# A change to a kernel

A Trainium2 kernel in raw Bass for eight cores. Each change is traced through the code before it is run; then its result is given, and at the end why.

## The inputs

From the reference program:

~~~python
kernel_name = 'mk_vit_tower_d1_tok_img768_r4_cf57db'
~~~

The reference program's inputs, by name, type and shape, before any split over the cores:

~~~text
x: float32 [32, 96, 96, 3]
L0_tok_W: float32 [768, 192]
L0_tok_b: float32 [192]
L0_tok_emb_table: float32 [38, 192]
L0_attn_w_qkv: float32 [576, 192]
L0_attn_w_proj: float32 [192, 192]
L0_attn_b_proj: float32 [192]
L0_ffn_ln1_g: float32 [192]
L0_ffn_ln1_b: float32 [192]
L0_ffn_in_proj_w: float32 [576, 192]
L0_ffn_in_proj_b: float32 [576]
L0_ffn_out_proj_w: float32 [192, 192]
L0_ffn_out_proj_b: float32 [192]
L0_ffn_ln2_g: float32 [192]
L0_ffn_ln2_b: float32 [192]
L0_ffn_router_w: float32 [8, 192]
L0_ffn_router_b: float32 [8]
L0_ffn_w1: float32 [8, 192, 768]
L0_ffn_b1: float32 [8, 768]
L0_ffn_w2: float32 [8, 768, 192]
L0_ffn_b2: float32 [8, 192]
~~~

## The kernel

This version passes the check below. Parts that the changes do not touch are left out, as marked.

~~~python
from contextlib import ExitStack
import numpy as np
import concourse.bass as bass
from concourse import mybir
F32 = mybir.dt.float32
ALU = mybir.AluOpType
ACT = mybir.ActivationFunctionType
AX = mybir.AxisListType
CORES, IMAGES, GRID, PATCH, D = 8, 32, 6, 16, 192
OWN = IMAGES // CORES
OTHERS = IMAGES - OWN
NPATCH = GRID * GRID
TOK = NPATCH + 1
S = TOK + 1
PADS = 64 - TOK
PD = PATCH * PATCH * 3
PC = PD // 128
KB = D // 2
OT = 2
PER = OWN // OT
OR = PER * S
XT = 8
XR = OTHERS * NPATCH // XT
TILES = OT + XT
TILE_ROWS = [OR] * OT + [XR] * XT
OWN_COLS = OWN * S
COLS = OWN_COLS + OTHERS * NPATCH
H, DH = 12, 16
HU = 3
NU = H // HU
NG = NU // 2
R = HU * S
UW = 64
UNITS = IMAGES * NU
ITERS = 6
NP = H // 2
HP = 64 + S
ALPHA = float(min(np.roots([1.0, 7.0, 15.0, 13.0]).real))
BETA = 7.0 + ALPHA
SHIFT = 13.0 / ALPHA / BETA
STEP = 0.25 * ALPHA * BETA
GROUPS = 4
E, DFF = 8, 768
FC = DFF // 128
EU = E * FC
RING = 12
H_BANKS = 6
FIRST_BLOCK = 4
BLOCKS = [range(0, FIRST_BLOCK)] + [range(j, min(j + H_BANKS, EU)) for j in range(FIRST_BLOCK, EU, H_BANKS)]
KC = D // 64
SPREAD = 3
WARM_UP = 7
FILL = {(0, 9): 8, (0, 11): 10}
LATE = [(1, 11), (1, 12)]
EPS = 1e-5
SCALE = DH ** -0.5
ROOT = float(np.float32(np.sqrt(PADS)))
BIG = 3.0e38
CHUNK_TILES = 2
CHUNK_IMAGES = CHUNK_TILES * XR // NPATCH
CHUNKS = [(0, OWN, 0, OT)] + [(OWN + i * CHUNK_IMAGES, CHUNK_IMAGES, OT + i * CHUNK_TILES, CHUNK_TILES)
                              for i in range(XT // CHUNK_TILES)]
HALVES = 2
KEY_IMAGES = OWN + 2 * CHUNK_IMAGES
def key_image(img):
    return img if img < OWN else OWN + (img - OWN) % (2 * CHUNK_IMAGES)
HALF_ROWS = [slice(0, 64), slice(64, 128)]
BATCHES = [(0, OWN, g, 0) for g in range(NG)]
for chunk in range(1, len(CHUNKS)):
    first = CHUNKS[chunk][0]
    for i, n in ((0, OWN), (OWN, CHUNK_IMAGES - OWN)):
        BATCHES += [(first + i, n, g, chunk) for g in range(NG)]
def last_batch(chunk):
    return max(b for b, batch in enumerate(BATCHES) if batch[3] == chunk)
BATCH_UNITS = [n * HALVES for _, n, _, _ in BATCHES]
UNIT0 = [sum(BATCH_UNITS[:b]) for b in range(len(BATCHES))]
OWN_UNITS = OWN * NU
SUM_ROWS = HU * len(BATCHES)
SUM_COLS = max(BATCH_UNITS) * S
FIRST_SUM, LAST_SUM = 0, len(BATCHES) - 1
C_ID = 0
C_SHIFT = C_ID + 128
C_W = C_SHIFT + S
C_HEAD = C_W + 1
C_ONE = C_HEAD + HU
C_HALF = C_ONE + 128
C_STACK = C_HALF + 1
C_SEL = C_STACK + 64
C_COLS = C_SEL + 2 * SUM_ROWS - HU
def build(nc, pat_own, pat_oth, w_tok, pos, b_tok, consts, wqk1, wv1, wproj1, bproj1, wqk2, bq2, bk2, wv2, bv2,
          wproj2, bproj2, affine, affine2, router, b_router, w1, w2, b1, b2, pick, out):
    with ExitStack() as ctx:
        embedding = ExitStack()
        scoring = ExitStack()
        def sb(name, shape, stack=ctx):
            return stack.enter_context(nc.sbuf_tensor(f"{name}_sb", shape, F32))
        def sem(name):
            return ctx.enter_context(nc.semaphore(name))
        def sems(name, n):
            return [sem(f"{name}{i}") for i in range(n)]
        pt_own = sb("pt_own", [128, OT, PC, OR], embedding)
        pt_oth = sb("pt_oth", [128, XT, PC, XR], embedding)
        wtok = sb("wtok", [128, PC, D], embedding)
        posb = sb("posb", [128, 3, D], embedding)
        btok = sb("btok", [128, 3, D], embedding)
        embedding_end = nc.sbuf_base
        embedding.close()
        X = [sb(f"x_{s}", [128, NP, S]) for s in range(OWN)]
        V = [sb(f"v_{s}", [128, NP, S]) for s in range(OWN)]
        W = [sb(f"w_{s}", [128, NP, S]) for s in range(OWN)]
        gall = [sb(f"gall_{s}", [128, NP, S]) for s in range(OWN)]
        at = sb("at", [S, OWN, H, S])
        ht = sb("ht", [128, RING, OWN_COLS])
        cb = sb("cb", [128, E, OWN_COLS])
        if nc.sbuf_base < embedding_end:
            sb("embedding_rest", [128, (embedding_end - nc.sbuf_base) // 4])
        qm = sb("qm", [128, NG, IMAGES, HU, S], scoring)
        kt = sb("kt", [128, NG, KEY_IMAGES, HALVES, S], scoring)
        xt = sb("xt", [KB, 2, COLS], scoring)
        ex = sb("ex", [R, UNITS, S], scoring)
        scoring_end = nc.sbuf_base
        scoring.close()
        w2t = sb("w2t", [128, E, FC * D])
        nt = sb("nt", [KB, OT, NG, OR])
        h2 = sb("h2", [OR, OT, D])
        u = sb("u", [OR, OT, D])
        ub = sb("ub", [OR, OT, D])
        xp = sb("xp", [OR, OT, D])
        xd = sb("xd", [OR, OT, KC, 2, 64])
        hacc = sb("hacc", [OR, OT, D])
        stat2 = sb("stat2", [OR, OT, 6])
        mv2 = sb("mv2", [OR, OT, 2])
        ve2 = sb("ve2", [OR, OT])
        rs2 = sb("rs2", [OR, OT])
        xn2 = sb("xn2", [OR, OT, D])
        x2 = [sb("x2a", [KB, OWN_COLS]), sb("x2b", [KB, OWN_COLS])]
        qm2 = sb("qm2", [128, NG, OWN, HU, S])
        v2 = sb("v2", [S, OWN, NU * UW])
        ot = sb("ot", [128, OT, NG, OR])
        xm = sb("xm", [128, KC, OWN_COLS])
        lg = sb("lg", [OR, OT, 2 * E])
        top8 = sb("top8", [OR, OT, 8])
        top2 = sb("top2", [OR, OT, 8])
        lrep = sb("lrep", [OR, OT, 2 * E])
        chosen = sb("chosen", [OR, OT, E])
        pe8 = sb("pe8", [OR, OT, E])
        psel = sb("psel", [OR, OT, E])
        psum1 = sb("psum1", [OR, OT])
        pinv1 = sb("pinv1", [OR, OT])
        cmb = sb("cmb", [OR, OT, E])
        yt = sb("yt", [128, KC, OWN_COLS])
        outs = sb("outs", [OR, OT, D])
        ex2 = sb("ex2", [R, OT, 2 * GROUPS, TOK])
        mx2, zs2, rz2 = [sb(n, [R, OT, 2 * GROUPS]) for n in ("mx2", "zs2", "rz2")]
        if nc.sbuf_base < scoring_end:
            sb("scoring_rest", [128, (scoring_end - nc.sbuf_base) // 4])
        assert nc.sbuf_base >= scoring_end
        kt2 = sb("kt2", [128, NG, OWN, HALVES, S])
        cst = sb("cst", [128, C_COLS])
        ident = cst[:, C_ID:C_ID + 128]
        shift_eye = cst[0:HP, C_SHIFT:C_SHIFT + S]
        wcol = cst[0:R, C_W:C_W + 1]
        sel = [cst[0:R, C_SEL + SUM_ROWS - (b + 1) * HU:C_SEL + 2 * SUM_ROWS - (b + 1) * HU] for b in range(len(BATCHES))]
        head = [cst[:, C_HEAD + h:C_HEAD + h + 1] for h in range(HU)]
        minus_half = cst[:, C_HALF:C_HALF + 1]
        stack = cst[:, C_STACK:C_STACK + 64]
        ones = cst[:, C_ONE:C_ONE + R]
        w1t = sb("w1t", [128, E, FC // 2, KC, 128])
        cmbt = sb("cmbt", [128, OWN_COLS])
        wqk = [[sb(f"wqk{l}{k}", [KB, 2 * NG, 128]) for k in range(2)] for l in range(2)]
        wv = [[sb(f"wv{l}{k}", [KB, (D, NU * UW)[l]]) for k in range(2)] for l in range(2)]
        wproj = [sb(f"wproj{l}", [(KB, 128)[l], NG, D]) for l in range(2)]
        bproj = [sb(f"bproj{l}", [OR, D]) for l in range(2)]
        bq = sb("bq", [128, NG, HU])
        bk = sb("bk", [128, NG])
        bv = sb("bv", [S, NU * UW])
        aff = sb("aff", [KB, 4])
        aff2 = sb("aff2", [128, 2 * KC])
        wr = sb("wr", [64, KC, E])
        br = sb("br", [OR, E])
        b1t = sb("b1t", [128, E, FC])
        b2t = sb("b2t", [128, D])
        pickt = sb("pickt", [128, E, 128])
        hown = sb("hown", [OR, OT, D])
        hx = sb("hx", [XR, 2, D])
        xn = sb("xn", [128, 2, D])
        stats = sb("stats", [128, 2, 6])
        mv = sb("mv", [128, 2, 2])
        veps = sb("veps", [128, 2])
        rstd = sb("rstd", [128, 2])
        mx = sb("mx", [R, UNITS])
        zs = sb("zs", [R, UNITS])
        zr = sb("zr", [R, UNITS])
        rz = sb("rz", [R, UNITS])
        rowsum = sb("rowsum", [R, UNITS])
        an = sb("an", [R, OWN, NU, S])
        vs = sb("vs", [S, OWN, D])
        ubd = sb("ubd", [128, OWN, NP, 2 * DH])
        red = sb("red", [R, 2])
        diag, fin = sb("diag", [R, 2, R]), sb("fin", [R, 3])
        cinv = sb("cinv", [R, 1])
        idle = sb("idle", [128, 256])
        ps = ctx.enter_context(nc.psum_tensor("ps", [128, 8, 512], F32))
        bank = [ps[:, i, :] for i in range(8)]
        emb_bank, qk_bank, tr_bank, sc_bank, cs_bank = bank[0:2], bank[2:4], bank[4], bank[5:7], bank[7]
        at_bank = tr_bank, emb_bank[1]
        U_ORDER = [OWN - 1, *range(OWN - 1)]
        u_bank = [qk_bank[0], qk_bank[1], sc_bank[1], cs_bank]
        inv_bank = [bank[0], bank[1], bank[4], bank[5]]
        chain_bank = [bank[0:4], bank[4:8]]
        pair_bank = [ps[:, 2:4, :], ps[:, 6:8, :]]
        spread_bank = [bank[5], bank[6], bank[2]]
        h_bank, y_bank, out_bank = [bank[0], bank[1], bank[3], bank[4], bank[2], bank[5]], bank[7], [bank[4], bank[0]]
        tok_in, consts_in, pos_in = sems("tok_in", 2), sem("consts_in"), sem("pos_in")
        patches_in = sems("patches_in", OT + XT)
        qk1_in, attn1_in, attn2_in, moe_in, w1_in, w2_in = (sem("qk1_in"), sem("attn1_in"), sem("attn2_in"), sem("moe_in"),
                                                           sem("w1_in"), sem("w2_in"))
        out_done = sem("out_done")
        idle_ready = sem("idle_ready")
        pos_ready, zeroed, zeroed2, cls_done = sem("pos_ready"), sem("zeroed"), sem("zeroed2"), sem("cls_done")
        dve_step = sem("dve_step")
        var2_done, veps2_done, rstd2_done = sems("var2_done", OT), sems("veps2_done", OT), sems("rstd2_done", OT)
        var_done, veps_done, rstd_done = sem("var_done"), sem("veps_done"), sem("rstd_done")
        emb_ps, h_done, xn_done, xt_ps, xt_sb = sem("emb_ps"), sem("h_done"), sem("xn_done"), sem("xt_ps"), sem("xt_sb")
        qk_ps, qk_sb = sem("qk_ps"), sem("qk_sb")
        sc_ps, sub_done, exp_done, rz_done, en_done, cs_ps = (sem("sc_ps"), sem("sub_done"), sem("exp_done"), sem("rz_done"),
                                                              sem("en_done"), sem("cs_ps"))
        an_done, at_ps, at_sb, gram_ps, gram_sb = sem("an_done"), sem("at_ps"), sem("at_sb"), sem("gram_ps"), sem("gram_sb")
        v_ps, v_sb, u_ps, u_sb = sem("v_ps"), sem("v_sb"), sem("u_ps"), sem("u_sb")
        diag_done, spread_ps, cinv_done = sem("diag_done"), sem("spread_ps"), sem("cinv_done")
        x_done, half_ps, r_done, vw_done = (sems("x_done", OWN), sems("half_ps", OWN), sems("r_done", OWN),
                                            sems("vw_done", OWN))
        zeroed3 = sem("zeroed3")
        nt_ps, nt_sb, proj_ps = sem("nt_ps"), sem("nt_sb"), sem("proj_ps")
        hown_b, h2_done, u_done, ub_done, xn2_done = sem("hown_b"), sem("h2_done"), sem("u_done"), sem("ub_done"), sem("xn2_done")
        x2_ps, x2_sb, qk2_ps, qk2_sb0, qk2_sb1 = sem("x2_ps"), sem("x2_sb"), sem("qk2_ps"), sem("qk2_sb0"), sem("qk2_sb1")
        v2_ps, v2_sb = sems("v2_ps", OT), sem("v2_sb")
        sc2_ps, sub2_done, exp2_done, an2_done = sem("sc2_ps"), sem("sub2_done"), sem("exp2_done"), sem("an2_done")
        at2_ps, at2_sb, ot_ps, ot_sb, mix_ps = (sem("at2_ps"), sem("at2_sb"), sem("ot_ps"),
                                                          sem("ot_sb"), sem("mix_ps"))
        xp_done, xm_n, xm_ps, xm_sb, router_ps, lsh_done, pe8_done = (sem("xp_done"), sem("xm_n"), sem("xm_ps"), sem("xm_sb"),
                                                                      sem("router_ps"), sem("lsh_done"), sem("pe8_done"))
        cmb_done, cmbt_ps, cmbt_sb, cb_ps, cb_sb0, cb_sb1 = (sem("cmb_done"), sem("cmbt_ps"), sem("cmbt_sb"), sem("cb_ps"),
                                                             sem("cb_sb0"), sem("cb_sb1"))
        h_ps, gelu_done, hc_done, down_done, yt_sb, yo_ps, outs_done = (
            sem("h_ps"), sem("gelu_done"), sem("hc_done"), sem("down_done"), sem("yt_sb"), sem("yo_ps"),
            sem("outs_done"))
        hacc_done = sem("hacc_done")
        cmbt_zero = sem("cmbt_zero")
        block = ctx.enter_context(nc.Block())
        GROUP_PIECES = HALVES + HU
        QK_PIECES = NG * GROUP_PIECES
        class Steps:
            def __init__(self, eng, sem_):
                self.eng, self.sem, self.n = eng, sem_, 0
            def done(self, ins):
                self.n += 1
                ins.then_inc(self.sem, 1)
            def wait(self):
                self.eng.wait_ge(self.sem, self.n)
        def cols(i):
            return slice(i * OR, (i + 1) * OR) if i < OT else slice(OWN_COLS + (i - OT) * XR, OWN_COLS + (i - OT + 1) * XR)
        def wide(ap, n):
            return ap.unsqueeze(2).to_broadcast([ap.shape[0], ap.shape[1], n])
        def pairs(b):
            return b[0:HP, 0:NP * S].rearrange("p (a n) -> p a n", n=S)
        def images_of(t):
            return range(t * PER, (t + 1) * PER)
        def unit_view(b, n, w=S):
            return b[0:R, 0:n * w].rearrange("p (a n) -> p a n", n=w)
        PE_ORDER = ("E0 E1 E2 T0 E3 T1 Q0 T2 E4 T3 S0 Q1 E5 M0 M1 S1 T4 E6 S2 T5 M2 M3 Q2 E7 M4 M5 S3 T6 E8 S4 T7 M6 M7 "
                    "Q3 E9 S5 T8 M8 M9 S6 T9 M10 M11 Q4 A0 M12 A1 M13 S7 A2 A3 V0 S8 V1 G0 G1 M14 M15 M16 M17 G2 G3").split()
        DVE_ORDER = ("F0 F1 B0 F2 B1 F3 B2 B3 F4 S0 S1 B4 N0 N1 F5 S2 S3 B5 N2 N3 F6 S4 S5 B6 N4 N5 F7 S6 S7 B7 N6 N7 F8 S8 S9 "
                     "B8 N8 N9 F9 S10 S11 B9 N10 N11 S12 S13 A0 N12 N13 S14 S15 N14 N15 S16 S17 N16 N17 G0 G1").split()
        ACT_ORDER = ("T0 T1 Q0 T2 T3 X0 X1 Q1 T4 X2 X3 T5 X4 X5 Q2 T6 X6 X7 T7 X8 X9 Q3 T8 X10 X11 T9 X12 X13 Q4 A0 A1 X14 X15 "
                     "A2 A3 V0 X16 X17 V1").split()
        POOL_ORDER = "R0 R1 R2 R3 R4 C0 N0 N1 R5 N2 N3 R6 N4 N5 R7 N6 N7 R8 N8 N9 R9 N10 N11 N12 N13 N14 N15 N16 N17".split()
        LAG = 1
        SEQUENCE = []
# ... lines 280 to 284 left out
        def spread_copy(copy, i):
            n = min(SPREAD, E - i * SPREAD)
            return copy(cb[:, i * SPREAD:i * SPREAD + n, :],
                        spread_bank[i][:, 0:n * OWN_COLS].rearrange("p (e n) -> p e n", e=n))
        def run_sequence(inverse, chain):
            for kind, t, k in SEQUENCE:
                if kind == "I":
                    inverse(t, k)
                else:
                    chain(t, k)
        def run_experts(units, down, chain):
            for n, block_units in enumerate(BLOCKS):
                units(block_units)
                if n == 0:
                    chain(1, 11)
                    chain(1, 12)
                elif down:
                    down(BLOCKS[n - 1])
            if down:
                down(BLOCKS[-1])
        def run(order, steps):
            for step in order:
                steps[step[0]](int(step[1:]))
# ... lines 308 to 347 left out
        def _(pe):
            mm = nc.tensor.matmul
            def tr(dst, src, n):
                return nc.tensor.transpose(dst, src, ident[0:n, 0:n])
            def keep_busy(free_bank, n):
                for _ in range(n):
                    mm(free_bank[:, 0:128], idle[:, 0:128], idle[:, 0:128], start=True, stop=True)
            pe.wait_ge(idle_ready, 1)
            for b in (0, 1, 4, 5):
                mm(bank[b][:, 0:256], idle[:, 0:128], idle[:, :], start=True, stop=True)
            def embed(i):
                if i > 0:
                    pe.wait_ge(patches_in[i], 16)
                if i >= 2:
                    pe.wait_ge(h_done, i - 1)
                m = TILE_ROWS[i]
                for k in range(PC):
                    if i == 0 and k % (PC // 2) == 0:
                        pe.wait_ge(tok_in[k // (PC // 2)], 32)
                    src = pt_own[:, i, k, :] if i < OT else pt_oth[:, i - OT, k, :]
                    last = mm(emb_bank[i % 2][0:m, 0:D], src, wtok[:, k, :], start=(k == 0), stop=(k == PC - 1))
                last.then_inc(emb_ps, 1)
            def turn(i):
                if i == 0:
                    pe.wait_ge(consts_in, 16)
                pe.wait_ge(xn_done, i + 1)
                if i >= 1:
                    pe.wait_ge(xt_sb, i)
                m = TILE_ROWS[i]
                tr(tr_bank[0:KB, 0:m], xn[0:m, i % 2, 0:KB], m)
                tr(tr_bank[0:KB, 128:128 + m], xn[0:m, i % 2, KB:D], m).then_inc(xt_ps, 1)
# ... lines 379 to 404 left out
                        last = mm(sc_bank[g][0:R, c:c + HALVES * S], qm[:, g, img + i, :, :].rearrange("p h n -> p (h n)"),
                                  kt[:, g, key_image(img + i), :, :].rearrange("p k n -> p (k n)"), start=True, stop=True)
                    last.then_inc(sc_ps, 1)
            def sums(b):
                pe.wait_ge(en_done, b + 1)
                n = BATCH_UNITS[b]
                mm(cs_bank[0:SUM_ROWS, 0:n * S], sel[b], ex[:, UNIT0[b]:UNIT0[b] + n, :].rearrange("p u n -> p (u n)"),
                   start=(b == FIRST_SUM), stop=(b == LAST_SUM)).then_inc(cs_ps, 1)
            def own_at(s):
                pe.wait_ge(an_done, 2)
                if s == 0:
                    pe.wait_ge(xt_sb, TILES)
                    pe.wait_ge(h_done, TILES)
                elif s >= 2:
                    pe.wait_ge(at_sb, s - 1)
                for t in range(NU):
                    last = tr(at_bank[s % 2][0:S, t * R:(t + 1) * R], an[:, s, t, :], R)
                last.then_inc(at_ps, 1)
            def own_v(half):
                if half == 0:
                    pe.wait_ge(attn1_in, ATTN1_IN)
                    pe.wait_ge(qk_sb, QK_PIECES * len(CHUNKS))
                for i in range(PER):
                    s = half * PER + i
                    dst = qk_bank[half][0:S, i * D:(i + 1) * D]
                    tok = slice(s * S, (s + 1) * S)
                    mm(dst, xt[:, 0, tok], wv[0][0][:, :], start=True, stop=False)
                    last = mm(dst, xt[:, 1, tok], wv[0][1][:, :], start=False, stop=True)
                last.then_inc(v_ps, 1)
            def own_gram(s):
                pe.wait_ge(at_sb, s + 1)
                if s == 1:
                    pe.wait_ge(at_sb, OWN)
                if s >= 2:
                    pe.wait_ge(gram_sb, s - 1)
                for h in range(H):
                    p, rows = h // 2, slice(h % 2 * 64, h % 2 * 64 + S)
                    last = mm(emb_bank[s % 2][rows, p * S:(p + 1) * S], at[:, s, h, :], at[:, s, h, :], start=True, stop=True)
                last.then_inc(gram_ps, 1)
            def own_u(i):
                s = U_ORDER[i]
                if i == 0:
                    pe.wait_ge(v_sb, OT)
                for h in range(H):
                    p, rows = h // 2, slice(h % 2 * 64, h % 2 * 64 + S)
                    last = mm(u_bank[i][rows, p * DH:(p + 1) * DH], at[:, s, h, :], vs[:, s, h * DH:(h + 1) * DH],
                              start=True, stop=True)
                last.then_inc(u_ps, 1)
            run(PE_ORDER, {"E": embed, "T": turn, "Q": qk, "S": scores, "M": sums, "A": own_at, "G": own_gram, "V": own_v})
            pe.wait_ge(diag_done, 2)
            mm(sc_bank[0][0:R, 0:2 * R], ones[0:R, :], diag[:, :, :].rearrange("p a n -> p (a n)"), start=True, stop=True)\
                .then_inc(spread_ps, 1)
            for i in range(2):
                own_u(i)
            def half_step(s, k):
                n = k // 2
                if k % 2 == 0:
                    pe.wait_ge(x_done[s], n + 1)
                    left, right = X[s], X[s]
                else:
                    pe.wait_ge(vw_done[s], 2 * (n + 1))
                    left, right = V[s], W[s]
                for h in range(H):
                    p, rows = h // 2, slice(h % 2 * 64, h % 2 * 64 + S)
                    last = mm(inv_bank[s][rows, p * S:(p + 1) * S], left[rows, p, :], right[rows, p, :], start=True, stop=True)
                last.then_inc(half_ps[s], 1)
            def project(src, l, t, dst):
                for g in range(NG):
                    last = mm(dst, src[:, t, g, :], wproj[l][:, g, :], start=(g == 0), stop=(g == NG - 1))
                return last
            def features(t, dst):
                tr(dst[0:KB, 0:OR], xn2[:, t, 0:KB], OR)
                return tr(dst[0:KB, OR:2 * OR], xn2[:, t, KB:D], OR)
            def values2(t, i):
                tok = slice((t * PER + i) * S, (t * PER + i + 1) * S)
                dst = chain_bank[t][1][0:S, i * 256:(i + 1) * 256]
                mm(dst, x2[0][:, tok], wv[1][0][:, :], start=True, stop=False)
                mm(dst, x2[1][:, tok], wv[1][1][:, :], start=False, stop=True).then_inc(v2_ps[t], 1)
            def chain(t, k):
                C = chain_bank[t]
                tok = slice(t * OR, (t + 1) * OR)
                images = range(t * PER, (t + 1) * PER)
                if k == 0:
                    pe.wait_ge(u_sb, 2 * OWN)
                    for s in images:
                        pe.wait_ge(x_done[s], ITERS + 1)
                    for s in images:
                        for p in range(NP):
                            g, j = p // 3, p % 3
                            c = g * OR + s % PER * S
                            last = mm(C[0][j * 32:(j + 1) * 32, c:c + S], ubd[0:HP, s, p, :], X[s][0:HP, p, :], start=True, stop=True)
                    last.then_inc(nt_ps, 1)
                if k == 1:
                    pe.wait_ge(nt_sb, t + 1)
                    project(nt, 0, t, C[1][0:OR, 0:D]).then_inc(proj_ps, 1)
                if k == 3:
                    pe.wait_ge(xn2_done, t + 1)
                    features(t, C[0]).then_inc(x2_ps, 1)
                if k == 4:
                    pe.wait_ge(x2_sb, 2 * (t + 1))
                    if t == 0:
                        pe.wait_ge(attn2_in, ATTN2_IN)
                    for g in range(NG):
                        for kind in range(2):
                            dst = C[2 + g][:, kind * OR:(kind + 1) * OR]
                            mm(dst, wqk[1][0][:, 2 * g + kind, :], x2[0][:, tok], start=True, stop=False)
                            last = mm(dst, wqk[1][1][:, 2 * g + kind, :], x2[1][:, tok], start=False, stop=True)
                        last.then_inc(qk2_ps, 1)
                    values2(t, 0)
                if k == 5:
                    for g, ready in enumerate((qk2_sb0, qk2_sb1)):
                        pe.wait_ge(ready, (HALVES + HU) * (t + 1))
                        if g == t == 0:
                            pe.wait_ge(zeroed2, 1)
                        for s in images:
                            c = s % PER * HALVES * S
                            last = mm(C[2 + g][0:R, c:c + HALVES * S], qm2[:, g, s, :, :].rearrange("p h n -> p (h n)"),
                                      kt2[:, g, s, :, :].rearrange("p k n -> p (k n)"), start=True, stop=True)
                    last.then_inc(sc2_ps, 1)
                    values2(t, 1)
                if k == 6:
                    pe.wait_ge(v2_sb, t + 1)
                    for s in images:
                        pe.wait_ge(an2_done, s + 1)
                        for i in range(NU):
                            last = tr(C[s % PER][0:TOK, i * R:(i + 1) * R], an[:, s, i, 0:TOK], R)
                        last.then_inc(at2_ps, 1)
                if k == 7:
                    pe.wait_ge(at2_sb, PER * (t + 1))
                    for g in range(NG):
                        for s in images:
                            for half in range(2):
                                i = 2 * g + half
                                c = (g * PER + s % PER) * R
                                last = mm(C[2][half * 64:half * 64 + 64, c:c + R],
                                          v2[0:TOK, s, i * UW:(i + 1) * UW],
                                          at[0:TOK, s, i * HU:(i + 1) * HU, :].rearrange("p h n -> p (h n)"), start=True, stop=True)
                    last.then_inc(ot_ps, 1)
                if k == 8:
                    pe.wait_ge(ot_sb, HU * (t + 1))
                    project(ot, 1, t, C[0][0:OR, 0:D]).then_inc(mix_ps, 1)
                if k == 9:
                    pe.wait_ge(xm_n, t + 1)
                    for c in range(KC):
                        last = tr(C[1][:, c * OR:(c + 1) * OR], xd[:, t, c, :, :].rearrange("p i n -> p (i n)"), OR)
                    last.then_inc(xm_ps, 1)
                if k == 10:
                    pe.wait_ge(xm_sb, KC * (t + 1))
                    if t == 0:
                        pe.wait_ge(moe_in, MOE_IN)
                    for c in range(KC):
                        last = mm(C[2][0:OR, 0:E], xm[0:64, c, tok], wr[:, c, :], start=(c == 0), stop=(c == KC - 1))
                    last.then_inc(router_ps, 1)
                if k == 11:
                    pe.wait_ge(cmb_done, t + 1)
                    tr(C[2][0:E, 0:OR], cmb[:, t, :], OR).then_inc(cmbt_ps, 1)
                if k == 12:
                    pe.wait_ge(cmbt_sb, OT)
                    for e in range(E):
                        i = e % SPREAD * OWN_COLS
                        last = mm(spread_bank[e // SPREAD][:, i:i + OWN_COLS], pickt[:, e, :], cmbt[:, :], start=True, stop=True)
                        if e % SPREAD == SPREAD - 1 or e == E - 1:
                            last.then_inc(cb_ps, 1)
            def hidden(units):
                for j in range(units.start, units.stop, 2):
                    e, f = j // FC, j % FC
                    if j == 0:
                        pe.wait_ge(w1_in, 16 * E)
                    if j == FIRST_BLOCK:
                        pe.wait_ge(cmbt_sb, OT)
                        pe.wait_ge(cb_sb0, 2)
                    if j >= H_BANKS:
                        pe.wait_ge(gelu_done, j + 2 - H_BANKS)
                    for c in range(KC):
                        for i, rows in enumerate(HALF_ROWS):
                            last = mm(h_bank[(j + i) % H_BANKS][:, 0:OWN_COLS], w1t[rows, e, f // 2, c, :], xm[rows, c, :],
                                      start=(c == 0), stop=(c == KC - 1))
                            if c == KC - 1:
                                last.then_inc(h_ps, 1)
            def down(units):
                if units.start == 0:
                    pe.wait_ge(w2_in, 16 * E)
                    for c in range(KC):
                        mm(y_bank[0:64, c * OWN_COLS:(c + 1) * OWN_COLS], b2t[:, c * 64:(c + 1) * 64], cmbt[:, :],
                           start=(c == 0), stop=False)
                for j in range(units.start, units.stop, 2):
                    pe.wait_ge(hc_done, j + 2)
                    for c in range(KC):
                        for i, rows in enumerate(HALF_ROWS):
                            e, f = (j + i) // FC, (j + i) % FC
                            last = mm(y_bank[rows, c * OWN_COLS:(c + 1) * OWN_COLS], w2t[:, e, f * D + c * 64:f * D + (c + 1) * 64],
                                      ht[:, (j + i) % RING, :], start=(j == 0 and i == 1 and c == 0), stop=(j + 2 == EU and c == KC - 1))
                            if c == KC - 1:
                                last.then_inc(down_done, 1)
            def inverse(t, k):
                for s in images_of(t):
                    half_step(s, k)
                if t == 0 and k < 2:
                    own_u(2 + k)
            def busy_chain(t, k):
                keep_busy(bank[3], FILL.get((t, k), 0))
                chain(t, k)
            run_sequence(inverse, busy_chain)
            run_experts(hidden, down, busy_chain)
            for t in range(OT):
                pe.wait_ge(yt_sb, t + 1)
                tok = slice(t * OR, (t + 1) * OR)
                for c in range(KC):
                    last = mm(out_bank[t][0:OR, c * 64:(c + 1) * 64], yt[:, c, tok], stack, start=True, stop=True)
                last.then_inc(yo_ps, 1)
        @block.scalar
        def _(act):
            def copy(dst, src, scale=1.0):
                return nc.scalar.activation(dst, src, ACT.Copy, scale=scale)
            def turned(i):
                act.wait_ge(xt_ps, i + 1)
                m = TILE_ROWS[i]
                copy(xt[:, :, cols(i)], tr_bank[0:KB, 0:256].rearrange("p (k n) -> p k n", k=2)[:, :, 0:m]).then_inc(xt_sb, 1)
            def qk(chunk):
                first, n, _, _ = CHUNKS[chunk]
                toks = (0, S) if chunk == 0 else (1, TOK)
                width = n * (toks[1] - toks[0])
                if chunk == 0:
                    act.wait_ge(consts_in, 16)
                    act.wait_ge(zeroed, 2)
                if chunk >= 3:
                    act.wait_ge(sc_ps, last_batch(chunk - 2) + 1)
                for g in range(NG):
                    act.wait_ge(qk_ps, chunk * NG + g + 1)
                    keys, queries = [qk_bank[g][:, i * width:(i + 1) * width].rearrange("p (b n) -> p b n", b=n) for i in range(2)]
                    for half, rows in enumerate(HALF_ROWS):
                        place = key_image(first)
                        copy(kt[rows, g, place:place + n, half, toks[0]:toks[1]], keys[rows]).then_inc(qk_sb, 1)
                    for h in range(HU):
                        copy(qm[:, g, first:first + n, h, toks[0]:toks[1]], queries, head[h]).then_inc(qk_sb, 1)
            def exp(b):
                act.wait_ge(sub_done, b + 1)
                part = ex[:, UNIT0[b]:UNIT0[b] + BATCH_UNITS[b], :]
                nc.scalar.activation(part, part, ACT.Exp, scale=SCALE).then_inc(exp_done, 1)
            def own_at(s):
                act.wait_ge(at_ps, s + 1)
                copy(at[:, s, :, :], at_bank[s % 2][0:S, 0:H * S].rearrange("p (h n) -> p h n", n=S)).then_inc(at_sb, 1)
            def own_v(half):
                act.wait_ge(v_ps, half + 1)
                copy(vs[:, half * PER:(half + 1) * PER, :],
                     qk_bank[half][0:S, 0:PER * D].rearrange("p (s n) -> p s n", s=PER)).then_inc(v_sb, 1)
            run(ACT_ORDER, {"T": turned, "Q": qk, "X": exp, "A": own_at, "V": own_v})
            def inverse(t, k):
                if t == k == 0:
                    act.wait_ge(cinv_done, 1)
                    act.wait_ge(gram_sb, OWN)
                    for s in (1, 3):
                        copy(X[s][0:HP, :, :], gall[s][0:HP, :, :], cinv[0:HP, :]).then_inc(x_done[s], 1)
                if k % 2 == 1:
                    for s in images_of(t):
                        act.wait_ge(half_ps[s], k + 1)
                        copy(X[s][0:HP, :, :], pairs(inv_bank[s]), STEP).then_inc(x_done[s], 1)
            def affine_out(dst, src, c, done):
                nc.scalar.activation(dst, src, ACT.Identity, bias=aff[:, c + 1:c + 2], scale=aff[:, c:c + 1]).then_inc(done, 1)
            def chain(t, k):
                C = chain_bank[t]
                tok = slice(t * OR, (t + 1) * OR)
                images = slice(t * PER, (t + 1) * PER)
                if k == 0:
                    act.wait_ge(nt_ps, t + 1)
                    copy(nt[:, t, :, :], C[0][0:KB, 0:NG * OR].rearrange("p (g n) -> p g n", g=NG)).then_inc(nt_sb, 1)
                if k == 3:
                    act.wait_ge(x2_ps, t + 1)
                    if t == 0:
                        act.wait_ge(attn2_in, ATTN2_IN)
                    affine_out(x2[0][:, tok], C[0][0:KB, 0:OR], 0, x2_sb)
                    affine_out(x2[1][:, tok], C[0][0:KB, OR:2 * OR], 2, x2_sb)
                if k == 4:
                    act.wait_ge(qk2_ps, NG * t + 1)
                    keys, queries = [C[2][:, i * OR:(i + 1) * OR].rearrange("p (b n) -> p b n", n=S) for i in range(2)]
                    if t == 0:
                        act.wait_ge(zeroed2, 1)
                    for half, rows in enumerate(HALF_ROWS):
                        nc.scalar.activation(kt2[rows, 0, images, half, :], keys[rows], ACT.Identity, bias=bk[rows, 0:1])\
                            .then_inc(qk2_sb0, 1)
                    for h in range(HU):
                        nc.scalar.activation(qm2[:, 0, images, h, :], queries, ACT.Identity, bias=bq[:, 0, h:h + 1], scale=head[h])\
                            .then_inc(qk2_sb0, 1)
                if k == 5:
                    act.wait_ge(sub2_done, t + 1)
                    nc.scalar.activation(ex2[:, t, :, :], ex2[:, t, :, :], ACT.Exp, scale=SCALE).then_inc(exp2_done, 1)
                if k == 6:
                    for i in range(PER):
                        act.wait_ge(at2_ps, PER * t + i + 1)
                        copy(at[0:TOK, t * PER + i, :, :], C[i][0:TOK, 0:H * S].rearrange("p (h n) -> p h n", n=S))\
                            .then_inc(at2_sb, 1)
                if k == 9:
                    act.wait_ge(xm_ps, t + 1)
                    if t == 0:
                        act.wait_ge(moe_in, MOE_IN)
                    for c in range(KC):
                        nc.scalar.activation(xm[:, c, tok], C[1][:, c * OR:(c + 1) * OR], ACT.Identity,
                                             bias=aff2[:, 2 * c + 1:2 * c + 2], scale=aff2[:, 2 * c:2 * c + 1]).then_inc(xm_sb, 1)
                if k == 10:
                    act.wait_ge(lsh_done, t + 1)
                    nc.scalar.activation(pe8[:, t, :], lg[:, t, 0:E], ACT.Exp).then_inc(pe8_done, 1)
                if k == 11:
                    act.wait_ge(cmbt_ps, t + 1)
                    if t == 0:
                        act.wait_ge(cmbt_zero, 1)
                    copy(cmbt[0:E, tok], C[2][0:E, 0:OR]).then_inc(cmbt_sb, 1)
                if k == 12:
                    for i in range(0, -(-E // SPREAD), 2):
                        act.wait_ge(cb_ps, i + 1)
                        spread_copy(copy, i).then_inc(cb_sb0, 1)
            def gelu(units):
                for j in units:
                    e, f = j // FC, j % FC
                    act.wait_ge(h_ps, j + 1)
                    if j >= RING:
                        act.wait_ge(down_done, j - RING + 1)
                    nc.scalar.activation(ht[:, j % RING, :], h_bank[j % H_BANKS][:, 0:OWN_COLS], ACT.Gelu, bias=b1t[:, e, f:f + 1])\
                        .then_inc(gelu_done, 1)
            run_sequence(inverse, chain)
            run_experts(gelu, None, chain)
            act.wait_ge(down_done, EU)
            for t in range(OT):
                tok = slice(t * OR, (t + 1) * OR)
                copy(yt[:, :, tok], y_bank[:, 0:KC * OWN_COLS].rearrange("p (c n) -> p c n", c=KC)[:, :, tok]).then_inc(yt_sb, 1)
        @block.vector
        def _(dve):
            VE = nc.vector
            st = Steps(dve, dve_step)
            def front(i):
                m = TILE_ROWS[i]
                pattern = 0 if i < OT else 1 + (i - OT) % 2
                h = hown[:, i, :] if i < OT else hx[:, i % 2, :]
                dve.wait_ge(emb_ps, i + 1)
                if i == 0:
                    dve.wait_ge(pos_ready, 1)
                if i >= OT + 2:
                    dve.wait_ge(xn_done, i - 1)
                VE.tensor_tensor(h, emb_bank[i % 2][0:m, 0:D], posb[0:m, pattern, :], ALU.add).then_inc(h_done, 1)
                dve.wait_ge(h_done, i + 1)
                st.done(VE.bn_stats(stats[0:m, i % 2, :], h))
                st.wait()
                VE.bn_aggr(mv[0:m, i % 2, :], stats[0:m, i % 2, :]).then_inc(var_done, 1)
            def back(i):
                m, p = TILE_ROWS[i], i % 2
                h = hown[:, i, :] if i < OT else hx[:, p, :]
                dve.wait_ge(rstd_done, i + 1)
                if i >= 2:
                    dve.wait_ge(xt_ps, i - 1)
                VE.tensor_scalar(xn[0:m, p, :], h, mv[0:m, p, 0:1], rstd[0:m, p:p + 1], ALU.subtract, ALU.mult).then_inc(xn_done, 1)
            def shift(b):
                n, u0 = BATCH_UNITS[b], UNIT0[b]
                src = unit_view(sc_bank[b % 2], n)
                dve.wait_ge(sc_ps, b + 1)
                st.done(VE.tensor_reduce(mx[:, u0:u0 + n], src, axis=AX.X, op=ALU.max))
                st.wait()
                VE.tensor_tensor(ex[:, u0:u0 + n, :], src, wide(mx[:, u0:u0 + n], S), ALU.subtract).then_inc(sub_done, 1)
            def norm(b):
                n, u0 = BATCH_UNITS[b], UNIT0[b]
                us = slice(u0, u0 + n)
                dve.wait_ge(exp_done, b + 1)
                st.done(VE.tensor_reduce(zs[:, us], ex[:, us, :], axis=AX.X, op=ALU.add))
                st.wait()
                st.done(VE.scalar_tensor_tensor(zr[:, us], ex[:, us, S - 1], float(PADS - 1), zs[:, us], ALU.mult, ALU.add))
                st.wait()
                VE.reciprocal(rz[:, us], zr[:, us]).then_inc(rz_done, 1)
                dve.wait_ge(rz_done, b + 1)
                st.done(VE.tensor_tensor(rowsum[:, us], zr[:, us], rz[:, us], ALU.mult))
            def own_a(_):
                for g in range(NG):
                    dve.wait_ge(en_done, g + 1)
                    units = ex[:, UNIT0[g]:UNIT0[g] + BATCH_UNITS[g], :].rearrange("p (s k) n -> p s k n", k=HALVES)
                    st.done(VE.tensor_scalar(an[:, :, g * HALVES:(g + 1) * HALVES, :], units, wcol, None, ALU.mult))
                st.wait()
                for g in range(NG):
                    pad = an[:, :, g * HALVES:(g + 1) * HALVES, S - 1]
                    VE.tensor_scalar(pad, pad, ROOT, None, ALU.mult).then_inc(an_done, 1)
            def own_g(s):
                dve.wait_ge(gram_ps, s + 1)
                VE.tensor_copy(gall[s][0:HP, :, :], pairs(emb_bank[s % 2])).then_inc(gram_sb, 1)
            def own_u(i):
                s = U_ORDER[i]
                if i == 0:
                    dve.wait_ge(zeroed3, 1)
                dve.wait_ge(u_ps, i + 1)
                for h in range(2):
                    rows = slice(h * 64, h * 64 + S)
                    VE.tensor_copy(ubd[rows, s, :, h * DH:(h + 1) * DH],
                                   u_bank[i][rows, 0:NP * DH].rearrange("p (a n) -> p a n", n=DH)).then_inc(u_sb, 1)
            VE.memset(idle[:, :], 0.0).then_inc(idle_ready, 1)
            st.done(VE.memset(red[:, :], 0.0))
            dve.wait_ge(consts_in, 16)
            run(DVE_ORDER, {"F": front, "B": back, "S": shift, "N": norm, "A": own_a, "G": own_g})
            st.wait()
            st.done(VE.tensor_reduce(red[:, 0:1], rowsum[:, :], axis=AX.X, op=ALU.max))
            st.wait()
            VE.tensor_scalar(diag[:, 0, :], ident[0:R, 0:R], red[:, 0:1], None, ALU.mult).then_inc(diag_done, 1)
            dve.wait_ge(cs_ps, len(BATCHES))
            st.done(VE.tensor_reduce(red[0:SUM_ROWS, 1:2], cs_bank[0:SUM_ROWS, 0:SUM_COLS], axis=AX.X, op=ALU.max))
            st.wait()
            VE.tensor_scalar(diag[:, 1, :], ident[0:R, 0:R], red[:, 1:2], None, ALU.mult).then_inc(diag_done, 1)
            for s in range(2, OWN):
# ... lines 806 to 830 left out
            def moments(t, src, after_, count):
                dve.wait_ge(after_, count)
                st.done(VE.bn_stats(stat2[:, t, :], src))
                st.wait()
                VE.bn_aggr(mv2[:, t, :], stat2[:, t, :]).then_inc(var2_done[t], 1)
            def normalize(t, dst, src, nth, done):
                dve.wait_ge(rstd2_done[t], nth)
                VE.tensor_scalar(dst, src, mv2[:, t, 0:1], rs2[:, t:t + 1], ALU.subtract, ALU.mult).then_inc(done, 1)
            def chain(t, k):
                C = chain_bank[t]
# ... lines 841 to 929 left out
            def weigh(units):
                if units.start == 0:
                    dve.wait_ge(cb_sb0, 2)
                    dve.wait_ge(cb_sb1, 1)
                for j in units:
                    dve.wait_ge(gelu_done, j + 1)
                    VE.tensor_tensor(ht[:, j % RING, :], ht[:, j % RING, :], cb[:, j // FC, :], ALU.mult).then_inc(hc_done, 1)
# ... lines 937 to 945 left out
        def _(pool):
            G = nc.gpsimd
            def inv_sqrt(dst, ve, var, nth, var_done, veps_done, rstd_done):
                pool.wait_ge(var_done, nth)
                G.tensor_scalar(ve, var, EPS, None, ALU.add).then_inc(veps_done, 1)
                pool.wait_ge(veps_done, nth)
                G.tensor_tensor(dst, ve, minus_half[0:dst.shape[0], :], ALU.pow).then_inc(rstd_done, 1)
            def tile(i):
                m, p = TILE_ROWS[i], i % 2
                inv_sqrt(rstd[0:m, p:p + 1], veps[0:m, p:p + 1], mv[0:m, p, 1:2], i + 1, var_done, veps_done, rstd_done)
            def softmax(b):
                us = slice(UNIT0[b], UNIT0[b] + BATCH_UNITS[b])
                pool.wait_ge(rz_done, b + 1)
                G.tensor_tensor(ex[:, us, :], ex[:, us, :], wide(rz[:, us], S), ALU.mult).then_inc(en_done, 1)
            def class_token(_):
                pool.wait_ge(qk_sb, QK_PIECES)
                for g in range(NG):
                    G.tensor_copy(qm[:, g, OWN:, :, 0], qm[:, g, 0, :, 0].unsqueeze(1).to_broadcast([128, OTHERS, HU]))\
                        .then_inc(cls_done, 1)
                    G.tensor_copy(kt[:, g, OWN:, :, 0], kt[:, g, 0, :, 0].unsqueeze(1).to_broadcast([128, KEY_IMAGES - OWN, HALVES])).then_inc(cls_done, 1)
# ... lines 966 to 978 left out
            def inverse(t, k):
                if k % 2 == 0:
                    for s in images_of(t):
                        pool.wait_ge(x_done[s], k // 2 + 1)
                        G.tensor_tensor(V[s][0:HP, :, :], X[s][0:HP, :, :], shift_eye.unsqueeze(1).to_broadcast([HP, NP, S]), ALU.add)\
                            .then_inc(r_done[s], 1)
            def chain(t, k):
                if k in (1, 2, 8):
                    nth = (1, 2, 8).index(k) + 1
                    inv_sqrt(rs2[:, t:t + 1], ve2[:, t:t + 1], mv2[:, t, 1:2], nth, var2_done[t], veps2_done[t], rstd2_done[t])
                if k == 2:
                    pool.wait_ge(attn2_in, ATTN2_IN)
                    pool.wait_ge(u_done, t + 1)
                    G.tensor_tensor(ub[:, t, :], u[:, t, :], bproj[1][:, :], ALU.add).then_inc(ub_done, 1)
                if k == 8:
                    pool.wait_ge(xp_done, t + 1)
                    G.tensor_tensor(hacc[:, t, :], h2[:, t, :], xp[:, t, :], ALU.add).then_inc(hacc_done, 1)
            run_sequence(inverse, chain)
def core_images(c):
    return [(c * OWN + i) % IMAGES for i in range(IMAGES)]
def kernel(**inputs):
# ... lines 1000 to 1004 left out
    def by_feature(rows):
        return rows.reshape(rows.shape[0], PC, 128).transpose(2, 1, 0)
# ... lines 1007 to 1019 left out
    consts[:, C_STACK:C_STACK + 64] = np.tile(np.eye(64, dtype=f), (2, 1))
# ... lines 1021 to 1031 left out
    UF = HU * DH
    def qk_columns(w):
        o = np.zeros((w.shape[1], 2 * NG, 128), f)
        for g in range(NG):
            for kind in range(2):
                for half in range(2):
                    r0 = (1 - kind) * D + (2 * g + half) * UF
                    o[:, 2 * g + kind, half * 64:half * 64 + UF] = w[r0:r0 + UF].T
        return o
    def qk_layout(w):
        return qk_columns(w)
    def v_dense(w):
        return w[2 * D:].T
    def proj_dense(w):
        return w.T.reshape(NG, KB, D).transpose(1, 0, 2)
    def v_layout(w):
        o = np.zeros((w.shape[1], NU, UW), f)
        o[:, :, 0:UF] = w[2 * D:].T.reshape(w.shape[1], NU, UF)
        return o.reshape(w.shape[1], NU * UW)
    def proj_layout(w):
        o = np.zeros((2, 64, NG, D), f)
        o[:, 0:UF] = w.T.reshape(NG, 2, UF, D).transpose(1, 2, 0, 3)
        return o.reshape(128, NG, D)
# ... lines 1055 to 1064 left out
    for n, name in enumerate(("g", "b")):
# ... lines 1066 to 1068 left out
        for c in range(KC):
            affine2[:, 2 * c + n] = np.tile(v2[c * 64:(c + 1) * 64], 2)
# ... lines 1071 to 1073 left out
    shared = {
        "w_tok": a["L0_tok_W"].reshape(PC, 128, D).transpose(1, 0, 2), "pos": pos, "b_tok": b_tok, "consts": consts,
        "wqk1": qk_layout(wq), "wv1": v_dense(wq), "wproj1": proj_dense(a["L0_attn_w_proj"]),
        "bproj1": np.tile(a["L0_attn_b_proj"], (OR, 1)),
        "wqk2": qk_layout(wi), "bq2": bq2, "bk2": bk2, "wv2": v_layout(wi),
        "bv2": np.tile(v_layout(bi.reshape(3 * D, 1)), (S, 1)),
        "wproj2": proj_layout(a["L0_ffn_out_proj_w"]), "bproj2": np.tile(a["L0_ffn_out_proj_b"], (OR, 1)), "affine": affine,
        "affine2": affine2, "router": a["L0_ffn_router_w"].T.reshape(KC, 64, E).transpose(1, 0, 2), "b_router": np.tile(a["L0_ffn_router_b"], (OR, 1)),
# ... lines 1082 to 1096 left out
    aps = {k: nc.dram_tensor(k, v.shape, F32, kind="ExternalInput").ap() for k, v in in_maps[0].items()}
    out = nc.dram_tensor("out", (OWN, TOK, D), F32, kind="ExternalOutput").ap()
# ... lines 1099 to 1102 left out
~~~

## The check

Each version is built for the chip and then run in the instruction-level simulator with its race detector on. The run must end, and the outputs must be finite and agree with the reference within bounds. A version can fail by a data race, a semaphore race, a deadlock, NaN or inf, wrong values, a read of memory that it has not written, or a refusal by the build. The simulator fills memory that was never written with NaN and refuses most reads of bytes that still belong to an earlier tile.

## Change 1, to the kernel above

~~~diff
--- before.py
+++ after.py
@@ -50,7 +50,7 @@
 KC = D // 64
 SPREAD = 3
 WARM_UP = 7
-FILL = {(0, 9): 8, (0, 11): 10}
+FILL = {(0, 9): 8, (0, 11): 10, (1, 11): 4}
 LATE = [(1, 11), (1, 12)]
 EPS = 1e-5
 SCALE = DH ** -0.5
@@ -602,7 +602,7 @@
                 if t == 0 and k < 2:
                     own_u(2 + k)
             def busy_chain(t, k):
-                keep_busy(bank[3], FILL.get((t, k), 0))
+                keep_busy(bank[7 if (t, k) == (1, 11) else 3], FILL.get((t, k), 0))
                 chain(t, k)
             run_sequence(inverse, busy_chain)
             run_experts(hidden, down, busy_chain)
~~~

### Trace

1. Hunk 1 adds `(1, 11): 4` to `FILL`, so the PE's `busy_chain(1, 11)` issues four filler matmuls instead of none. Hunk 2 picks the filler target: `bank[7]` for (1, 11), `bank[3]` otherwise. Touched: PSUM bank 7, columns 0:128, all 128 partitions. No semaphore changes.

2. Where does the new code run? `run_experts(hidden, down, busy_chain)` takes `BLOCKS[0] = range(0, 4)`, calls `hidden(0..3)`, then `chain(1, 11)` and `chain(1, 12)`. PE order is therefore h units 0 to 3, four fillers, then the wait on `cmb_done` 2 and the transpose into `C[2]` = bank 6. The old keys (0, 9) and (0, 11) still resolve to bank 3, as before.

3. Operands: `mm(free_bank[:, 0:128], idle[:, 0:128], idle[:, 0:128], start=True, stop=True)` has K = 128, M = 128, N = 128, fp32, 512 B in one 2 KiB bank. `idle` is written by `VE.memset(idle[:, :], 0.0).then_inc(idle_ready, 1)`, and the PE waits `idle_ready` 1 at its start. `idle` is allocated on `ctx` after both overlays, so nothing overlaps it. The values are zeros, with no NaN.

4. Would bank 3 have been in use there? `h_bank[2]` is bank 3, which unit 2 fills and ACT reads for Gelu with only `h_ps` between. The new index avoids it. `h_bank` is 0, 1, 3, 4, 2, 5, and `spread_bank` is 5, 6, 2, so bank 7 is in neither list.

5. Who used bank 7 earlier? Early users are `cs_bank` and `u_bank[3]`. DVE's reduction of the sums precedes the second `diag_done`, and the PE waits `diag_done` 2. The U copies end at `u_sb` 8, which the PE awaits in chain k = 0 (`2 * OWN`). Both close.

6. Chain t = 1 has `chain_bank[1] = bank[4:8]`, so `C[3]` is bank 7. At k = 4, g = 1 it receives keys and queries; the PE waits `qk2_sb1` for `(HALVES + HU) * 2 = 10` before k = 5 overwrites them. At k = 5 the scores of g = 1 go to `C[3]`, and `pair_bank[1]` (banks 6:8) gives their view.

7. Can the score readers still be active when the filler starts? At k = 6 the PE waits `an2_done` up to s + 1 = 4. The DVE chain body that raises it is left out; its data path is visible: ACT's Exp waits `sub2_done` 2, works in place on `ex2`, and raises `exp2_done`; the normalized `an` depends on that result. The subtraction from PSUM must be finished before the Exp. The filler follows k = 6 to 10 on the PE queue, so those readers are ordered before it.

8. Later steps of t = 1: k = 6 writes C[0] and C[1] (s % 2), k = 7 C[2], k = 8 C[0], k = 9 C[1], k = 10 C[2], k = 11 C[2]. The PE puts nothing into bank 7 after k = 5, so there is no live result for a filler to destroy, and no product for another engine to read at the same time.

9. Next question: does the filler disturb `y_bank = bank[7]`? The first down call is `down(BLOCKS[0])`, after `hidden(4..9)`, hence after the fillers. The PSUM page of the Trainium skill says matmuls write in issue order and that `first_mm` clears the bits of the whole bank over the quadrants written. The fillers leave bits set on columns 0:128 in all four quadrants.

10. Rows 0:64: the b2 matmul has `start=(c == 0)`. c = 0 clears quadrants 0 and 1 and writes columns 0:152; c = 1 (152:304) and c = 2 (304:456) find clear bits and overwrite. Then j = 0, i = 0 adds. Rows 64:128: `start=(j == 0 and i == 1 and c == 0)` clears quadrants 2 and 3 and writes 0:152; i = 1 with c = 1 and 2 overwrites onto clear bits. Middle trip j = 24 and last trip j = 46 only add. No filler comes in between.

11. Is any accumulation group open in bank 7 when a filler starts it? The k = 5 scores use `start=True, stop=True`, and each filler closes itself. The open groups of `y_bank` start later. In bank 7 the neighbours are K = 128 matmuls, so the row-tile collision of two PE writes does not arise.

12. Final reader: ACT copies `y_bank` after `down_done` reaches 48, long after. Semaphore counts are unaffected, because `keep_busy` has no `then_inc`; the four fillers wait on nothing and cannot block. Lines 280 to 284, which build `SEQUENCE`, are left out; the printed `run_experts` call places (1, 11).

13. Weighing: the riskiest new access is the filler write into bank 7 against DVE's reads of the t = 1 scores, closed by `pe.wait_ge(an2_done, s + 1)`; the `y_bank` bits are closed by the two starts in `down`. A clean pass is forecast.

Verdict before the run: it passes the check (chance of passing: 95 in 100).

### Result

The version passed the check. It also gave the right result on a Trainium2 chip.

## Why change 1 passed

A near version failed with a data race:

~~~text
PsumBankConflict: PSUM bank conflict (core 0): Activation READ(ps) and the earlier PE WRITE(ps) both use PSUM bank 3, partitions 0-31, and nothing orders them: the earlier instruction is PE instruction #1050 and engine Activation is only synchronized with PE instructions through #1045.
Prior Instruction I-1374 :  PE Matmult out=[dt.float32@ps_set+1536:[[4096, 128], [1, 128]]] in=[dt.float32@idle_sb_set:[[256, 128], [1, 128]], dt.float32@idle_sb_set:[[256, 128], [1, 128]]] start_tensor_calc=True stop_tensor_calc=True tile_size=(128, 128) tile_position=(0, 0) 
[cut]
~~~

From that version to this one:

~~~diff
--- before.py
+++ after.py
@@ -603,5 +603,5 @@
                     own_u(2 + k)
             def busy_chain(t, k):
-                keep_busy(bank[3], FILL.get((t, k), 0))
+                keep_busy(bank[7 if (t, k) == (1, 11) else 3], FILL.get((t, k), 0))
                 chain(t, k)
             run_sequence(inverse, busy_chain)
~~~

The easiest break is a filler matmul landing in a PSUM bank that another engine still reads. `hidden` has just filled `h_bank` 0 to 3, which are banks 0, 1, 3, 4. ACT's Gelu reads them after only `act.wait_ge(h_ps, j + 1)`, and nothing makes the PE wait for that read before the filler.

The line that keeps it right is `keep_busy(bank[7 if (t, k) == (1, 11) else 3], ...)`. Bank 7 is in neither `h_bank` nor `spread_bank`. Its last earlier PE user is the k = 5 scores of t = 1, which the PE passes only after `pe.wait_ge(an2_done, s + 1)` in k = 6. Its next use, `y_bank`, comes later in PE order and opens with its own starts.

The near version put the four fillers in bank 3. The message reports PE #1050, an `idle_sb` matmul, against an Activation read of bank 3, with Activation synchronized only through PE #1045. The read is likely the Gelu of unit 2, since `h_bank[2]` is bank 3; the Activation instruction is not named. The deciding rule is in the message and the PSUM page: two engines on one bank and quadrant need an ordering, whatever the values written.

The trace in hindsight. The forecast was right. Step 4 decided it: it found that `h_bank[2]` is bank 3 and that Gelu reads it behind `h_ps` alone, which is the near version's conflict, and that bank 7 is in neither list. The recount agrees: `OWN_COLS` is 152, so `y_bank` uses 456 columns; `EU` is 48, with last trip j = 46; `u_sb` reaches 8 and `qk2_sb1` 10. Step 7 rests partly on the left-out DVE chain body, where the readers of the t = 1 scores and the `an2_done` increments stand; the simulator pass settles that no unordered access is reported there. The correct chip result supports the bank choice on the chip as well. Step 12 rests the place of (1, 11) on the printed `run_experts`, with `SEQUENCE` left out.

To carry over. When filler matmuls are added or moved on the PE, list every bank whose last result another engine may still be reading at that point in PE order, and choose a bank whose readers the PE has already waited for and whose next accumulation group opens with its own start.
